# A change to a kernel

A Trainium2 kernel in raw Bass. Each change is traced through the code before it is run; then its result is given, and at the end why.

## The inputs

From the reference program:

~~~python
kernel_name = 'mk_conv_attn_hybrid_d2_conv_nchw256_r4_57004c'
~~~

The reference program's inputs, by name, type and shape:

~~~text
x: float32 [8, 64, 56, 56]
L0_conv_weight: float32 [64, 576]
L1_attn_Wq: float32 [64, 64]
L1_attn_bq: float32 [64]
L1_attn_Wk: float32 [64, 64]
L1_attn_bk: float32 [64]
L1_attn_Wv: float32 [64, 64]
L1_attn_bv: float32 [64]
L1_ffn_gate_w: float32 [64, 16]
L1_ffn_gate_b: float32 [16]
L1_ffn_w1: float32 [16, 64, 128]
L1_ffn_w2: float32 [16, 64, 128]
L1_ffn_w3: float32 [16, 128, 64]
~~~

## The kernel

This version passes the check below. Parts that the changes do not touch are left out, as marked.

~~~python
import concourse.bass as bass
from concourse import mybir
from contextlib import ExitStack
f32 = mybir.dt.float32
f32r = mybir.dt.float32r
i32 = mybir.dt.int32
u32 = mybir.dt.uint32
ALU = mybir.AluOpType
ACT = mybir.ActivationFunctionType
AX = mybir.AxisListType
BATCHES, CHANNELS, SIDE = 8, 64, 56
TOKENS = SIDE * SIDE
ROWS = 8
CHUNK = ROWS * SIDE
CHUNKS = TOKENS // CHUNK
ALL = BATCHES * CHUNKS
TILE = 112
PER = CHUNK // TILE
TILES = TOKENS // TILE
PAD = SIDE + 2
TAPS = 9
EXPERTS, HIDDEN, TOP = 16, 128, 2
SLOTS = 128
SORTED_MOST = TOP * TOKENS // SLOTS + EXPERTS - 1
SLICE = -(-SORTED_MOST // CHUNKS)
PAIRS = SLICE // 2
SORTED_TILES = SLICE * CHUNKS
DIGIT = EXPERTS.bit_length() - 1
LAST_PAIRS = -(-(SORTED_MOST - SLICE * (CHUNKS - 1)) // 2)
ALL_PAIRS = PAIRS * (CHUNKS - 1) + LAST_PAIRS
FX_PARTS = ((0, 3), (3, PAIRS))
# ... lines 32 to 58 stand in the diff
    engine.nop(nofuse=True)
class Link:
    def __init__(self, engine, sem, start):
        self.engine, self.sem, self.start, self.count = engine, sem, start, 0
    def __call__(self, instruction, apart=False):
        instruction.then_inc(self.sem, 1)
        self.count += 1
        (wait_apart if apart else type(self.engine).wait_ge)(self.engine, self.sem, ONE + self.start + self.count)
class At:
# ... lines 68 to 74 left out
    def index(self, stage):
        first = CHUNKS * self.u - LAG[stage] + (self.c if self.static else 1)
        last = first if self.static else first + CHUNKS - 3
        if last < 0:
            return 0
        if first >= ALL:
            return ALL
        return CHUNKS * self.u - LAG[stage] + self.c
    def active(self, stage):
# ... lines 84 to 87 left out
        first = CHUNKS * self.u - LAG[stage] + (self.c if self.static else 1)
        return 0 <= first < ALL
    def batch(self, stage):
        return (CHUNKS * self.u - LAG[stage] + (self.c if self.static else 1)) // CHUNKS
# ... lines 92 to 94 left out
        index = self.index("experts")
# ... lines 96 to 98 left out
    def chunk(self, stage):
        return self.index(stage) - CHUNKS * self.batch(stage)
def iterations(engine, body):
    for u in range(-2, BATCHES + 4):
        if u == -2:
            body(At(u, CHUNKS - 1))
        elif u < BATCHES + 3:
            for c in range(CHUNKS):
                body(At(u, c))
        else:
            body(At(u, 0))
# ... lines 110 to 116 stand in the diff
    out_v = out.rearrange("b c h w -> b c (h w)")
    ctx = ExitStack()
    with ctx:
        def sb(name, shape, dt=f32):
            return ctx.enter_context(nc.sbuf_tensor(name, shape, dt))
        def pb(name, shape, dt=f32):
            return ctx.enter_context(nc.psum_tensor(name, shape, dt))
        ident = sb("ident", [128, 128])
        pair_mean = sb("pair_mean", [128, 128])
        before = sb("before", [TILE, TILE])
# ... lines 127 to 132 left out
        not_first = sb("not_first", [TILE, EXPERTS * TILES])
        raw_w = sb("raw_w", [128, TAPS * CHANNELS])
        raw_a = sb("raw_a", [CHANNELS, 3, CHANNELS])
        wT = sb("wT", [128, TAPS, 128], f32r)
        wq_a = sb("wq_a", [CHANNELS, 2, CHANNELS])
        wk_a = sb("wk_a", [CHANNELS, 2, CHANNELS])
        wv_a = sb("wv_a", [CHANNELS, 2, CHANNELS])
# ... lines 140 to 147 stand in the diff
        x_st = sb("x_st", [128, CHUNK])
        gn_stats = sb("gn_stats", [128, CHUNKS, 6])
        gn_mv = sb("gn_mv", [128, 2])
        gn_mean, gn_d, gn_q, gn_e, gn_var, gn_rstd, gn_bias = [
# ... lines 152 to 160 left out
        ln2_s = sb("ln2_s", [TILE, 4, PER])
        ln_c = sb("ln_c", [TILE, PER, CHANNELS])
        ln2_c = sb("ln2_c", [TILE, PER, CHANNELS])
# ... lines 164 to 167 left out
        q_a = sb("q_a", [128, 2, CHUNK], f32r)
        q_b = sb("q_b", [128, 2, CHUNK], f32r)
        prob = [sb(f"prob{i}", [TILE, CHUNK]) for i in range(PROBS)]
        max_part = sb("max_part", [TILE, PER, CHUNKS])
        max_neg = sb("max_neg", [TILE, PER])
# ... lines 173 to 180 stand in the diff
        top8_i = sb("top8_i", [TILE, PER, 8], u32)
        top_f = sb("top_f", [TILE, PER, TOP])
        pick1 = sb("pick1", [TILE, EXPERTS, TILES])
        pick2 = sb("pick2", [TILE, EXPERTS, TILES])
# ... lines 185 to 187 left out
        picks = sb("picks", [TILE, EXPERTS, TILES])
        in_tile = sb("in_tile", [TILE, EXPERTS, TILES])
        upto = sb("upto", [TILE, EXPERTS, TILES])
        total_i = sb("total_i", [TILE, EXPERTS], i32)
        padded = sb("padded", [TILE, EXPERTS])
        run_end = sb("run_end", [TILE, EXPERTS])
        run_start = sb("run_start", [TILE, EXPERTS])
        tile_expert_f = sb("tile_expert_f", [TILE, SORTED_TILES])
        digit = sb("digit", [TILE, SLICE])
        digits = sb("digits", [TILE, CHUNKS, SLICE])
        code_f = sb("code_f", [TILE, CHUNKS, 2])
# ... lines 199 to 219 stand in the diff
        t_out = sb("t_out", [TILE, PER, 128])
        out_s = sb("out_s", [CHANNELS, CHUNK])
        ps_s = [pb(f"ps_s{i}", [128, 512]) for i in range(2)]
        ps_m = [pb(f"ps_m{i}", [128, 512]) for i in range(2)]
        ps_o = pb("ps_o", [128, 512])
        ps_x = pb("ps_x", [128, 512])
        ps_y = pb("ps_y", [128, 512])
        ps_z = pb("ps_z", [128, 512])
        started = ctx.enter_context(nc.semaphore("started"))
        names = """weights_in w12_in w_twice wt_done wt_ready w_link aug_link aug_ready qk_prod_done qk_hi_ready qk_ready consts pool_chain
            w12_link w12_ready image_in w3_in x_st_in stats_done gn_link gn_mean_ready gn_mean_done gn_dev_ready gn_var_done
            gn_var_ready gn_rstd_ready gn_scale_ready xh_in xg_ready xg_hi_ready xg_lo_ready border_ready
            conv_done xconv_ready tt_done tok_ready ln_link ln_var ln_rstd xn_link xn_ready xt_done
# ... lines 233 to 242 stand in the diff
        def cols(c):
            return bass.ds(c * CHUNK, CHUNK)
        def tiles(c):
            return bass.ds(c * PER, PER)
        def wide(ap, shape):
            return ap.to_broadcast(shape)
# ... lines 249 to 253 left out
        def _(sp):
            sp.wait_ge(started, 1)
            for half in range(2):
                for c in range(CHUNKS):
                    sp.dma_start(first_image[c][64 * half:64 * half + 64, :], x_v[0, :, c * CHUNK:(c + 1) * CHUNK])\
                        .then_inc(s["image_in"], 16)
            for half in range(2):
                sp.dma_start(raw_w[64 * half:64 * half + 64, :], conv_w).then_inc(s["weights_in"], 16)
            for m, w in enumerate((wq, wk, wv)):
                sp.dma_start(raw_a[:, m, :], w).then_inc(s["weights_in"], 16)
            for to, bias in ((wq_a[:, 0, 0:1], bq), (wk_a[:, 1, 0:1], bk), (wv_a[:, 0, 0:1], bv), (wv_a[:, 1, 0:1], bv)):
# ... lines 265 to 271 stand in the diff
                    sp.dma_start(xh[64 * half:64 * half + 64, rows, :].rearrange("p h w -> p (h w)"),
                                 x_v[b, :, bass.ds(first * SIDE, (rows.stop - rows.start) * SIDE)])\
                        .then_inc(s["xh_in"], 16)
            def load_slice(at, part):
                nxt = At(at.next_u, at.next_c) if at.static else None
                active, b, c, count = (at.active("experts"), at.batch("experts"), at.chunk("experts") + 1, PAIRS) \
                    if nxt is None else \
                    (nxt.active("experts"), nxt.batch("experts"), nxt.chunk("experts"), nxt.pair_count())
                first, last = FX_PARTS[part]
                if active and first < count:
                    if part == 0:
                        wait_apart(sp, s["scattered"], ZEROS + (b + 1) * (16 * TOP * TILES))
# ... lines 284 to 293 stand in the diff
                sp.dma_start(out_v[at.batch("combine"), :, cols(at.chunk("combine"))], out_s[:]).then_inc(s["stored"], 16)
            def body(at, following=None):
                if at.active("stats") and at.u > -2:
                    n = at.n + 2 * CHUNKS
                    wait_apart(sp, s["stats_done"], ONE + n)
                    for half in range(2):
                        sp.dma_start(x_st[64 * half:64 * half + 64, :], x_v[at.u + 2, :, cols(at.c)])\
                            .then_inc(s["x_st_in"], 16)
                if at.active("combine"):
                    k = at.index("combine")
                    wait_apart(sp, s["c_ready"], ONE + k)
                    sp.dma_start(tc[:].rearrange("p a c -> p (a c)"),
                                 kept[bass.ds(k, 1)].rearrange("a p c -> (a p) c")).then_inc(s["tc_in"], 16)
                if at.u == -2:
                    sp.wait_ge(s["stats_done"], ONE + CHUNKS)
                    sp.dma_start(w3s[:], w3.rearrange("e h c -> h e c")).then_inc(s["w3_in"], 16)
                    load_halo(0, 0, 0, slice(1, ROWS + 2), 0)
                if at.u == -1:
                    for pair in [at.c, at.c + 1] if at.static and at.c == CHUNKS - 1 else [at.c]:
                        wait_apart(sp, s["w12_ready"], ONE + pair)
                        for half in range(2):
                            for m, w in enumerate((w1, w2)):
                                sp.dma_start((th, up)[m][64 * half:64 * half + 64],
                                             w[bass.ds(pair * 2, 2)].rearrange("e c h -> c e h")).then_inc(s["w12_in"], 16)
                if at.active("post"):
                    r = at.index("post")
                    wait_apart(sp, s["o_used"], ONE + r + 1)
                    sp.dma_start(kept[bass.ds(r, 1)].rearrange("a p c -> (a p) c"),
                                 t_now[:].rearrange("p a c -> p (a c)")).then_inc(s["t_out_dma"], 16)
                if at.active("pre") and following is not None:
                    b, c, rows = following
# ... lines 325 to 331 left out
                if at.active("experts"):
                    many = 2 * at.pair_count()
                    wait_apart(sp, s["fy_ready"], ONE + at.pairs_before() + at.pair_count())
                    if at.batch("experts") >= 2:
                        wait_apart(sp, s["gathered"], ZEROS + (at.batch("experts") - 1) * (16 * TOP * TILES))
                    sp.dma_start(sorted_y[at.batch("experts") % 2][bass.ds(at.chunk("experts") * (SLICE * SLOTS), many * SLOTS)]
                                 .rearrange("(t p) c -> p t c", p=SLOTS), fy[:, 0:many, :]).then_inc(s["fy_out"], 16)
# ... lines 339 to 350 left out
            sp.wait_ge(s["stored"], ONE + 16 * ALL)
        @block.gpsimd
        def _(pool):
# ... lines 354 to 359 left out
            chain = Link(pool, s["pool_chain"], 0)
# ... lines 361 to 380 left out
            chain(g.memset(not_first[:], 1.0))
            chain(g.memset(not_first[:].rearrange("p (e t) -> p e t", t=TILES)[:, :, 0:1], 0.0))
            for part in (xg_hi, xg_lo):
                chain(g.memset(part[:].bitcast(f32), 0.0))
            for p in range(2):
                chain(g.memset(v_s[p][:, :, 0:1], 1.0))
            chain(g.memset(xn[:, :, :, 0:1].bitcast(f32), 1.0))
            chain(g.memset(wq_a[:, 1, 0:1], 0.0))
            chain(g.memset(wk_a[:, 0, 0:1], 0.0))
# ... lines 390 to 433 stand in the diff
            def norm2(at):
# ... lines 435 to 441 stand in the diff
                    wait_apart(pool, s["gn_var_ready"], ONE + at.u + 3)
                    g.tensor_tensor(gn_rstd[:], gn_var[:], minus_half[:, 0:1], ALU.pow).then_inc(s["gn_rstd_ready"], 1)
            iterations(pool, body)
        @block.scalar
        def _(act):
            a = nc.scalar
            act.wait_ge(started, 1)
            def normed(at):
                n, rows = at.index("pre"), halo(at)
                act.wait_ge(s["gn_scale_ready"], ONE + at.batch("pre") + 1)
# ... lines 452 to 455 left out
            def hold(at):
                wait_apart(act, s["o_used"], ONE + at.n)
                a.activation(tok_held[:], tok[:, tiles(at.c), :], ACT.Copy).then_inc(s["held"], 1)
            def tokens(at):
                n = at.index("pre")
                if at.attends:
                    act.wait_ge(s["held"], ONE + at.n + 1)
# ... lines 463 to 466 left out
            def turned(at):
                n = at.index("pre")
                act.wait_ge(s["xt_done"], ONE + n + 1)
                a.activation(k_a[at.batch("pre") % 2][:, cols(at.c)], ps_y[:, 0:CHUNK], ACT.Copy).then_inc(s["k_ready"], 1)
            def turned2(at):
                r = at.index("post")
                act.wait_ge(s["r_t_done"], ONE + r + 1)
                act.wait_ge(s["logit_done"], ONE + r)
                a.activation(xn2T[:], ps_y[:, 0:CHUNK], ACT.Copy).then_inc(s["r_t_ready"], 1)
            def gate_exp(at):
                r = at.index("post")
                act.wait_ge(s["gate_d_ready"], ONE + r + 1)
                act.wait_ge(s["gate_ready"], ONE + r)
                a.activation(gate_e[:], gate_d[:], ACT.Exp).then_inc(s["gate_e_ready"], 1)
            def combined(at):
                k = at.index("combine")
                act.wait_ge(s["c_t_done"], ONE + k + 1)
                act.wait_ge(s["stored"], ONE + k * 16)
                a.activation(out_s[:], ps_y[0:CHANNELS, 0:CHUNK], ACT.Copy).then_inc(s["out_ready"], 1)
            def expert(at, name, pair):
                f = at.pairs_before() + pair
# ... lines 488 to 494 stand in the diff
                    a.activation(th[:], ps_x[:].rearrange("p (t m h) -> p t m h", t=2, m=2)[:, :, 0, :],
                                 ACT.Tanh, scale=0.5).then_inc(s["th_ready"], 1)
                elif name == "turn":
                    act.wait_ge(s["ht_done"], ONE + f + 1)
                    act.wait_ge(s["y_done"], ONE + f)
                    a.activation(hidT[:], (ps_z if at.attends else ps_m[0])[:, 0:2 * SLOTS], ACT.Copy).then_inc(s["ht_ready"], 1)
                elif name == "down":
                    act.wait_ge(s["y_done"], ONE + f + 1)
                    if pair == 0:
                        act.wait_ge(s["fy_out"], ONE + at.index("experts") * 16)
                    a.activation(fy[:, 2 * pair:2 * pair + 2, :],
                                 (ps_x if at.attends else ps_m[1])[:, 0:2 * CHANNELS].rearrange("p (t c) -> p t c", c=CHANNELS),
                                 ACT.Copy, scale=0.5).then_inc(s["fy_ready"], 1)
# ... lines 508 to 517 left out
            def body(at):
                for i in range(TILES):
                    if at.attends:
                        act.wait_ge(s["s_done"], ONE + at.n * TILES + (i + 1))
                        a.activation(prob[(at.n * TILES + i) % PROBS][:], ps_s[i % 2][0:TILE, 0:CHUNK], ACT.Exp).then_inc(s["p_ready"], 1)
                    if i == Z_AFTER and at.active("post"):
                        act.wait_ge(s["pv_done"], ONE + at.index("post") * TILES + TILES)
                        act.wait_ge(s["outp_done"], ONE + at.index("post"))
                        a.activation(z_s[:], ps_o[:, 0:CHUNK], ACT.Copy).then_inc(s["z_ready"], 1)
# ... lines 527 to 537 left out
                    next_queries(0)
                    next_shift(0)
            iterations(act, body)
        @block.vector
# ... lines 542 to 548 stand in the diff
            hi = k_a[0][:, 0:512]
            minus = lambda m, many: raw_a[:, m, 0:1].to_broadcast([CHANNELS, many])
            for twin in range(2):
                v.tensor_tensor(wq_a[:, twin, KEYS], raw_a[:, 0, KEYS], minus(0, CHANNELS - 1), ALU.subtract)
                v.tensor_tensor(wk_a[:, twin, KEYS], raw_a[:, 1, KEYS], minus(1, CHANNELS - 1), ALU.subtract)
                last = v.tensor_tensor(wv_a[:, twin, KEYS], raw_a[:, 2, KEYS], minus(2, CHANNELS - 1), ALU.subtract)
            last.then_inc(s["aug_ready"], 1)
            for g in range(3):
# ... lines 557 to 561 left out
                many = min(4, TAPS - 4 * g)
                to = wT[:, 4 * g:4 * g + many, :].rearrange("p a b -> p (a b)")
                v.tensor_copy(to[0:64, :], ps_x[0:64, 0:128 * many])
                v.tensor_copy(hi[64:128, 0:128 * many], ps_x[64:128, 0:128 * many]).then_inc(s["w_link"], 1)
                dve.wait_ge(s["w_link"], ONE + g + 1)
                v.tensor_tensor(to[64:128, :], ps_x[64:128, 0:128 * many], hi[64:128, 0:128 * many].bitcast(f32),
                                ALU.subtract).then_inc(s["wt_ready"], 1)
                dve.wait_ge(s["wt_ready"], ONE + g + 1)
            dve.wait_ge(s["qk_prod_done"], ONE + 1)
            v.tensor_copy(w_out[:, 0:CHANNELS], ps_y[:, 128:128 + CHANNELS])
            v.tensor_scalar(qk_hi[:], ps_y[:, 0:128], 0.125, None, ALU.mult).then_inc(s["qk_hi_ready"], 1)
            dve.wait_ge(s["qk_hi_ready"], ONE + 1)
            v.scalar_tensor_tensor(out=qk_lo[:], in0=ps_y[:, 0:128], scalar=0.125, in1=qk_hi[:].bitcast(f32),
                                   op0=ALU.mult, op1=ALU.subtract).then_inc(s["qk_ready"], 1)
# ... lines 576 to 590 stand in the diff
                link(v.tensor_reduce(ln_s[:, 0, :], source, AX.X, ALU.add))
                link(v.tensor_scalar(ln_s[:, 1, :], ln_s[:, 0, :], 1.0 / CHANNELS, None, ALU.mult))
                link(v.tensor_tensor(ln_c[:], source, ln_s[:, 1, :].unsqueeze(2).to_broadcast([TILE, PER, CHANNELS]),
                                     ALU.subtract))
                link(v.tensor_tensor(ln_q[:], ln_c[:], ln_c[:], ALU.mult))
                link(v.tensor_reduce(ln_s[:, 1, :], ln_q[:], AX.X, ALU.add))
                v.tensor_scalar(ln_s[:, 2, :], ln_s[:, 1, :], 1.0 / CHANNELS, LN_EPS, ALU.mult, ALU.add)\
                    .then_inc(s[var_sem], 1)
            def stats(at):
                n = at.n + 2 * CHUNKS
                if at.u == -2:
                    dve.wait_ge(s["image_in"], ONE + CHUNKS * 32)
                    for c in range(CHUNKS):
                        v.bn_stats(gn_stats[:, c, :], first_image[c]).then_inc(s["stats_done"], 1)
                else:
                    dve.wait_ge(s["x_st_in"], ONE + (n - CHUNKS + 1) * 32)
                    v.bn_stats(gn_stats[:, bass.ds(at.c, 1), :].rearrange("p a b -> p (a b)"), x_st[:]).then_inc(s["stats_done"], 1)
# ... lines 608 to 621 left out
            def scale(b):
                link = Link(dve, s["gn_link"], b * 4 + 3)
                dve.wait_ge(s["gn_var_done"], ONE + b + 1)
                v.tensor_scalar(gn_var[:], ps_y[:, 1:2], GN_EPS, None, ALU.add).then_inc(s["gn_var_ready"], 1)
                dve.wait_ge(s["gn_rstd_ready"], ONE + b + 1)
                link(v.tensor_tensor(gn_q[:], gn_mean[:], gn_rstd[:], ALU.mult))
                v.tensor_scalar(gn_bias[:], gn_q[:], -1.0, None, ALU.mult).then_inc(s["gn_scale_ready"], 1)
            def normed(at):
                n, rows = at.index("pre"), halo(at)
# ... lines 631 to 633 left out
                v.tensor_copy(xg_hi[inner], xg_f[:, rows, :]).then_inc(s["xg_hi_ready"], 1)
# ... lines 635 to 649 left out
            def norm1(at):
# ... lines 651 to 653 left out
            def apply1(at):
# ... lines 655 to 670 left out
            def reduces(n, which):
                for m in which:
                    dve.wait_ge(s["max_done"], ONE + n * TILES + (m + 1))
                    v.tensor_reduce(max_part[:, m % PER, m // PER:m // PER + 1],
                                    ps_m[m % 2][0:TILE, 0:CHUNK], AX.X, ALU.max).then_inc(s["max_red"], 1)
# ... lines 676 to 679 left out
            def attended(at):
# ... lines 681 to 683 left out
                dve.wait_ge(s["held"], ONE + r + 1)
                o = ps_y[0:TILE, 0:PER * OCOLS].rearrange("p (t c) -> p t c", c=OCOLS)
                v.reciprocal(row_inv[:], o[:, :, CHANNELS]).then_inc(s["o_link"], 1)
                dve.wait_ge(s["o_link"], ONE + r + 1)
                for j in range(PER):
                    last = v.scalar_tensor_tensor(
                        out=t_now[:, j, :], in0=o[:, j, 0:CHANNELS], scalar=row_inv[:, j:j + 1],
# ... lines 691 to 700 stand in the diff
                layer_norm(Link(dve, s["ln2_link"], r * 5), t_now[:], "r_var", ln2_c, ln2_s)
# ... lines 702 to 713 stand in the diff
                link = Link(dve, s["r_link"], r * 4)
                v.tensor_tensor(logit[:], ps_y[0:TILE, 0:PER * EXPERTS].rearrange("p (t e) -> p t e", e=EXPERTS),
                                gate_bb[:].unsqueeze(1).to_broadcast([TILE, PER, EXPERTS]), ALU.add)\
                    .then_inc(s["logit_used"], 1)
                wait_apart(dve, s["logit_used"], ONE + r + 1)
# ... lines 719 to 723 left out
                v.tensor_tensor(gate_d[:], top8[:, :, 1], top8[:, :, 0], ALU.subtract).then_inc(s["gate_d_ready"], 1)
# ... lines 725 to 731 left out
            def gates_of(at):
                r, b, here = at.index("post"), at.batch("post"), tiles(at.chunk("post"))
                link = Link(dve, s["gates_link"], r * 2)
                dve.wait_ge(s["gate_e_ready"], ONE + r + 1)
# ... lines 736 to 743 left out
            def route_total(b, link):
                dve.wait_ge(s["total_done"], ONE + b + 1)
                v.tensor_copy(flat3(in_tile), ps_y[0:TILE, 0:EXPERTS * TILES]).then_inc(s["total_ready"], 1)
                dve.wait_ge(s["total_ready"], ONE + b + 1)
            def route_rank(b, link):
# ... lines 749 to 752 left out
                v.tensor_tensor(flat3(upto), flat3(upto), ps_y[0:TILE, 0:EXPERTS * TILES], ALU.add).then_inc(s["rank_ready"], 1)
# ... lines 754 to 765 left out
            def route_slots(b, link):
                v.tensor_copy(slot[:, b % 4, :, :], slot_f[:]).then_inc(s["slots_ready"], 1)
                dve.wait_ge(s["slots_ready"], ONE + b + 1)
            def route_experts(b, link, part):
# ... lines 770 to 775 left out
                if part == 4:
                    link(v.tensor_scalar(tile_expert_f[:], tile_expert_f[:], float(EXPERTS - 1), None, ALU.min))
                    link(v.tensor_tensor(digits[:], tile_expert_f[:].rearrange("p (a b) -> p a b", b=SLICE),
                                         digit[:].unsqueeze(1).to_broadcast([TILE, CHUNKS, SLICE]), ALU.mult))
                    for m, (first, last) in enumerate(FX_PARTS):
                        one = v.tensor_reduce(code_f[:, :, m], digits[:, :, 2 * first:2 * last], AX.X, ALU.add)
                    link(one)
                    v.tensor_copy(codes[:, b % 4, :, :], code_f[:]).then_inc(s["experts_ready"], 1)
            ROUTE = {15: route_total, 16: route_rank, 17: route_runs, 18: route_start, 19: lambda b, l: route_slot(b, l, 0),
                     20: lambda b, l: route_slot(b, l, 1), 21: route_slots,
                     **{22 + k: (lambda b, l, k=k: route_experts(b, l, k)) for k in range(5)}}
# ... lines 787 to 797 stand in the diff
                                           op0=ALU.add, op1=ALU.mult).then_inc(s["f_link"], 1)
                    dve.wait_ge(s["f_link"], ONE + f + 1)
                    dve.wait_ge(s["ht_done"], ONE + f)
                    v.tensor_tensor(hid[:], up[:], both[:, :, 1, :], ALU.mult).then_inc(s["hid_ready"], 1)
            def combine(at):
                k, b = at.index("combine"), at.batch("combine")
                dve.wait_ge(s["gathered"], ZEROS + (k + 1) * (16 * TOP * PER))
                dve.wait_ge(s["tc_in"], ONE + (k + 1) * 16)
                link = Link(dve, s["c_link"], k * 2)
                for m, got in enumerate((got1, got2)):
                    last = v.tensor_tensor(got[:], got[:], gates[:, b % 4, m, tiles(at.chunk("combine"))].unsqueeze(2)
                                           .to_broadcast([TILE, PER, CHANNELS]), ALU.mult)
                link(last)
                link(v.tensor_tensor(got1[:], got1[:], got2[:], ALU.add))
# ... lines 812 to 818 stand in the diff
                routes = at.static and at.c == 0 and at.active("post")
                b = at.batch("post")
                done = 0
                link = Link(dve, s["rt_link"], b * 25)
# ... lines 823 to 851 left out
        def _(pe):
# ... lines 853 to 855 left out
            twice = xg_f[:].rearrange("p h w -> p (h w)")
# ... lines 857 to 870 left out
            def maxima(n, u, which):
                for m in which:
# ... lines 873 to 881 left out
                    t.matmul(ps_m[m % 2][0:TILE, 0:CHUNK],
                             q_a[:, bass.ds(n % 2, 1), j * TILE:(j + 1) * TILE].rearrange("p a c -> p (a c)"),
                             k_a[u % 2][:, kb * CHUNK:(kb + 1) * CHUNK], start=True, stop=True).then_inc(s["max_done"], 1)
# ... lines 885 to 910 left out
            class Bank:
                def __init__(self):
                    self.readers = []
                def take(self, *readers):
                    for name, count in self.readers:
                        wait_apart(pe, s[name], ONE + count)
                    self.readers = list(readers)
            bank_x, bank_y, bank_z, bank_turn, bank_down = Bank(), Bank(), Bank(), Bank(), Bank()
# ... lines 919 to 927 left out
            def tokens(at):
# ... lines 929 to 943 left out
            def queries(n, u, c):
# ... lines 945 to 947 left out
                t.matmul(ps_y[:, 0:CHUNK], qk_lo[:], k_a[u % 2][:, cols(c)], start=False, stop=True).then_inc(s["q_done"], 1)
            def attended(at):
                r = at.index("post")
                bank_y.take(("o_used", r + 1))
                pe.wait_ge(s["z_ready"], ONE + r + 1)
                for j in range(PER):
                    last = t.matmul(ps_y[0:TILE, j * OCOLS:(j + 1) * OCOLS], z_s[:, j * TILE:(j + 1) * TILE], w_out[:],
                                    start=True, stop=True)
                last.then_inc(s["outp_done"], 1)
            def turned2(at):
                r = at.index("post")
# ... lines 959 to 965 stand in the diff
                bank_y.take(("logit_used", r + 1))
                for j in range(PER):
                    last = t.matmul(ps_y[0:TILE, j * EXPERTS:(j + 1) * EXPERTS], xn2T[:, j * TILE:(j + 1) * TILE],
                                    gate_s[:], start=True, stop=True)
                last.then_inc(s["logit_done"], 1)
            def combined(at):
                k = at.index("combine")
                bank_y.take(("out_ready", k + 1))
                wait_apart(pe, s["c_ready"], ONE + k + 1)
                for j in range(PER):
                    last = t.transpose(ps_y[:, j * TILE:(j + 1) * TILE], t_out[:, j, :], ident[0:TILE, 0:TILE])
                last.then_inc(s["c_t_done"], 1)
            def mean(at):
                if at.static and at.c == CHUNKS - 1:
# ... lines 980 to 982 left out
                    t.matmul(ps_y[:, 0:1], pair_mean[:], gn_mv[:, 0:1], start=True, stop=True).then_inc(s["gn_mean_done"], 1)
            def variance(at):
                if at.static and at.c == CHUNKS - 1:
                    b = at.u + 2
                    pe.wait_ge(s["gn_dev_ready"], ONE + b + 1)
                    t.matmul(ps_y[:, 1:2], pair_mean[:], gn_e[:], start=True, stop=True).then_inc(s["gn_var_done"], 1)
            flat_picks = picks[:].rearrange("p e t -> p (e t)")
            def route_total(b):
                bank_y.take(("total_ready", b + 1))
                pe.wait_ge(s["picks_ready"], ONE + b + 1)
                t.matmul(ps_y[0:TILE, 0:EXPERTS * TILES], ones[:], flat_picks, start=True, stop=True).then_inc(s["total_done"], 1)
            def route_rank(b):
                bank_y.take(("rank_ready", b + 1))
                t.matmul(ps_y[0:TILE, 0:EXPERTS * TILES], before[:], flat_picks, start=True, stop=True).then_inc(s["rank_done"], 1)
            picked = {}
            def expert(at, name, pair):
# ... lines 999 to 1011 stand in the diff
                    last.then_inc(s["fx_t_done"], 1)
                    for part, (first, last) in enumerate(FX_PARTS):
                        if pair == first:
                            code = pe.value_load(
                                codes[0:1, at.batch("experts") % 4, bass.ds(at.chunk("experts"), 1), part:part + 1]
                                .rearrange("p a b -> p (a b)"), min_val=0, max_val=EXPERTS ** (2 * (last - first)) - 1)
                            for j in range(2 * (last - first)):
# ... lines 1019 to 1030 stand in the diff
                    pe.wait_ge(s["hid_ready"], ONE + f + 1)
                    for j in range(2):
                        last = t.transpose((ps_z if at.attends else ps_m[0])[:, j * SLOTS:(j + 1) * SLOTS], hid[:, j, :],
                                           ident[:])
                    last.then_inc(s["ht_done"], 1)
                elif name == "down":
                    (bank_x if at.attends else bank_down).take(("fy_ready", f + 1))
                    pe.wait_ge(s["ht_ready"], ONE + f + 1)
# ... lines 1039 to 1042 left out
                    last.then_inc(s["y_done"], 1)
# ... lines 1044 to 1046 left out
            def body(at):
                pre, post, k = (at.index(n) for n in ("pre", "post", "combine"))
# ... lines 1049 to 1058 left out
                for i in range(TILES):
# ... lines 1060 to 1064 left out
                    first = i - 1 - GROUP
# ... lines 1066 to 1110 left out
~~~

## The check

Each version is built for the chip and then run in the instruction-level simulator with its race detector on. The run must end, and the outputs must be finite and agree with the reference within bounds. A version can fail by a data race, a semaphore race, a deadlock, NaN or inf, wrong values, a read of memory that it has not written, or a refusal by the build. The simulator fills memory that was never written with NaN and refuses most reads of bytes that still belong to an earlier tile. The race detector takes semaphore waits and drains, with what follows from them, as order. Queue order serves between TensorE's matmuls and transposes, except in the row-tile case below; on another engine it does not order a compute instruction's write after an earlier compute instruction's read, whatever the distance. It also counts as data races, when nothing orders them, two engines on one PSUM bank and 32-partition quadrant, reads included; two matmuls from different row tiles of one tiling mode into one bank and quadrant; and two Pool instructions in which different Q7 cores both read or both write the same 16 partitions, the cores being counted from each operand's start partition. A wait on an engine's compute instruction covers its earlier compute instructions. Most reads of SBUF or PSUM bytes last written under another tensor's name are refused, padding included.

## Change 1, to the kernel above

~~~diff
--- before.py
+++ after.py
@@ -32,27 +32,27 @@
 OCOLS = CHANNELS + 1
 GN_EPS, LN_EPS = 1e-5, 1e-5
 ONE = 1
-ZEROS = 16 * CHUNKS
+ZEROS = 2 * 16 * CHUNKS
 assert SLICE % 2 == 0 and TOKENS % CHUNK == 0 and 0 < LAST_PAIRS <= FX_PARTS[0][1]
 LAG = {"pre": -CHUNKS, "post": 1, "scatter": 1 + CHUNKS, "experts": 1 + 2 * CHUNKS, "combine": 1 + 3 * CHUNKS}
-STEPS = [(2, "pre", "normed"), (3, "scatter", "rows"),
+STEPS = [(2, "pre", "normed"),
          (4, "post", "attended"), (4, "post", "residual"), (4, "post", "norm2"), (4, "pre", "conv"), (4, "pre", "convolved"),
-         (6, "held", "hold"), (6, "post", "apply2"), (7, "pre", "tokens"), (8, "post", "turned2"), (8, "pre", "norm1"),
+         (6, "held", "hold"), (7, "pre", "tokens"), (7, "post", "apply2"), (8, "post", "turned2"), (8, "pre", "norm1"),
          (10, "post", "gate"), (11, "post", "picked"), (12, "post", "gate_exp"), (12, "pre", "apply1"),
          (13, "post", "gates"), (14, "pre", "turned"), (19, "combine", "combine"), (21, "combine", "combined"), (21, "stats", "stats"),
          (22, "stats", "mean"), (23, "stats", "deviation"), (24, "stats", "variance"), (25, "stats", "scale")]
 EXPERT_STEPS = sorted(
     (at + 5 * g, order, name, g) for g in range(PAIRS) for at, order, name in
-    ((1, 1, "fx"), (1, 2, "fx_low"), (3, 3, "hidden"), (3, 4, "gated"), (5, 0, "turn"), (7, 2, "down")))
+    ((1, 1, "fx"), (3, 3, "hidden"), (3, 4, "gated"), (5, 0, "turn"), (7, 2, "down")))
 EXPERT_STEPS_ALONE = sorted(
     (at + 4 * g, order, name, g) for g in range(PAIRS) for at, order, name in
-    ((0, 0, "fx"), (0, 1, "fx_low"), (3, 0, "hidden"), (3, 1, "gated"), (5, 0, "turn"), (8, 1, "down")))
+    ((0, 0, "fx"), (3, 0, "hidden"), (3, 1, "gated"), (5, 0, "turn"), (8, 1, "down")))
 NEXT_QUERIES = 0
 KEYS = slice(1, CHANNELS)
 MAX_FROM, MAX_TO = 2, 25
 GROUP = 4
 Z_AFTER = 2
-PROBS = 8
+PROBS = 6
 SHIFT = 26
 def wait_apart(engine, sem, value):
     engine.wait_ge(sem, value)
@@ -110,7 +110,7 @@
 def build(nc, x, conv_w, wq, bq, wk, bk, wv, bv, gate_w, gate_b, w1, w2, w3, out):
     def scratch(name, shape):
         return nc.dram_tensor(name, shape, f32, kind="Internal").ap()
-    sorted_x = [scratch(f"sorted_x{p}", (2 * ALL_PAIRS * SLOTS, CHANNELS)) for p in range(2)]
+    sorted_x = [scratch(f"sorted_x{p}", (2 * ALL_PAIRS * SLOTS, 2 * CHANNELS)) for p in range(2)]
     sorted_y = [scratch(f"sorted_y{p}", (2 * ALL_PAIRS * SLOTS, CHANNELS)) for p in range(2)]
     kept = scratch("kept", (ALL, TILE, PER * CHANNELS))
     x_v = x.rearrange("b c h w -> b c (h w)")
@@ -140,8 +140,7 @@
         qk_hi = sb("qk_hi", [128, 128], f32r)
         qk_lo = sb("qk_lo", [128, 128], f32r)
         w_out = sb("w_out", [128, OCOLS])
-        w_hi = sb("w_hi", [128, 2 * HIDDEN], f32r)
-        w12 = sb("w12", [128, EXPERTS, 2 * HIDDEN], f32r)
+        w12 = [sb(f"w12_{part}", [128, EXPERTS, 2 * HIDDEN], f32r) for part in ("hi", "lo")]
         w3s = sb("w3s", [HIDDEN, EXPERTS, CHANNELS])
         gate_s = sb("gate_s", [128, EXPERTS])
         gate_bb = sb("gate_bb", [TILE, EXPERTS])
@@ -173,8 +172,7 @@
         z_s = sb("z_s", [128, CHUNK])
         row_inv = sb("row_inv", [TILE, PER])
         t_now = sb("t_now", [TILE, PER, CHANNELS])
-        xn2 = sb("xn2", [TILE, TILES, CHANNELS])
-        xn2_now = sb("xn2_now", [TILE, PER, 128])
+        xn2 = sb("xn2", [TILE, TILES, 2, CHANNELS], f32r)
         xn2T = sb("xn2T", [128, CHUNK])
         logit = sb("logit", [TILE, PER, EXPERTS])
         top8 = sb("top8", [TILE, PER, 8])
@@ -199,21 +197,16 @@
         codes = sb("codes", [TILE, 4, CHUNKS, 2], i32)
         slot_f = sb("slot_f", [TILE, TOP, TILES])
         slot = sb("slot", [TILE, 4, TOP, TILES], u32)
-        row_now = sb("row_now", [TILE, PER, CHANNELS])
-        slot_to = sb("slot_to", [TILE, TOP, PER], u32)
-        slot_of = sb("slot_of", [TILE, TOP, PER], u32)
         fx = sb("fx", [SLOTS, SLICE, 2, CHANNELS])
-        fx_hi = sb("fx_hi", [128, 2 * SLOTS], f32r)
-        fx_lo = sb("fx_lo", [128, 2 * SLOTS], f32r)
+        fxT = sb("fxT", [128, 2 * SLOTS], f32r)
         th = sb("th", [SLOTS, 2, HIDDEN])
         up = sb("up", [SLOTS, 2, HIDDEN])
         hid = sb("hid", [SLOTS, 2, HIDDEN])
         hidT = sb("hidT", [HIDDEN, 2 * SLOTS])
         fy = sb("fy", [SLOTS, SLICE, CHANNELS])
-        first_st = sb("first_st", [128, 2 * CHUNK])
-        spare = (first_st[:], w3s[:].rearrange("p e c -> p (e c)"),
+        spare = (w3s[:].rearrange("p e c -> p (e c)"),
                  fx[:].rearrange("p t a c -> p (t a c)"))
-        first_image = [at[:, half * CHUNK:(half + 1) * CHUNK] for at in spare for half in range(2)] + [x_st[:]]
+        first_image = [at[:, half * CHUNK:(half + 1) * CHUNK] for at in spare for half in range(2)] + [z_s[:], xn2T[:], x_st[:]]
         got1 = sb("got1", [TILE, PER, CHANNELS])
         got2 = sb("got2", [TILE, PER, CHANNELS])
         tc = sb("tc", [TILE, PER, CHANNELS])
@@ -233,10 +226,10 @@
             q_done q_ready k_ready
             qa_ready max_done max_red maxneg_ready shiftT_done shift_ready s_done p_ready pv_done
             z_ready outp_done o_link o_used t_out_dma
-            ln2_link r_var r_rstd r_xn_ready r_t_done r_t_ready logit_done r_link gates_link logit_used gate_d_ready gate_e_ready
+            ln2_link r_var r_rstd xn2_link r_xn_ready r_t_done r_t_ready logit_done r_link gates_link logit_used gate_d_ready gate_e_ready
             gate_ready picks_ready total_done total_ready rank_done rank_ready rt_link slots_ready experts_ready
-            slot_to_ready row_ready held scattered fx_a_in fx_b_in fx_t_done fx_hi_ready fx_lo_ready h_done th_ready f_link hid_ready ht_done
-            ht_ready y_done fy_ready fy_out slot_of_ready gathered tc_in c_link c_ready c_t_done out_ready
+            held scattered fx_a_in fx_b_in fx_t_done fxT_ready h_done th_ready f_link hid_ready ht_done
+            ht_ready y_done fy_ready fy_out gathered tc_in c_link c_ready c_t_done out_ready
             stored""".split()
         s = {n: ctx.enter_context(nc.semaphore(n)) for n in names}
         block = ctx.enter_context(nc.Block())
@@ -265,7 +258,8 @@
                 sp.dma_start(to, bias.rearrange("(c a) -> c a", a=1)).then_inc(s["weights_in"], 16)
             sp.dma_start(gate_bb[:], gate_b.rearrange("(a c) -> a c", a=1).partition_broadcast(TILE)
                          .rearrange("p a c -> p (a c)")).then_inc(s["weights_in"], 16)
-            sp.dma_start(gate_s[0:CHANNELS, :], gate_w).then_inc(s["weights_in"], 16)
+            for half in range(2):
+                sp.dma_start(gate_s[64 * half:64 * half + 64, :], gate_w).then_inc(s["weights_in"], 16)
             def load_halo(b, c, first, rows, count):
                 wait_apart(sp, s["xconv_ready"], ONE + count)
                 for half in range(2):
@@ -284,10 +278,9 @@
                     if at.active("experts"):
                         wait_apart(sp, s["fx_t_done"], ONE + at.pairs_before() + min(last, at.pair_count()))
                     last = min(last, count)
-                    for twice in range(2):
-                        sp.dma_start(fx[:, 2 * first:2 * last, twice, :],
-                                     sorted_x[b % 2][bass.ds((c * SLICE + 2 * first) * SLOTS, 2 * (last - first) * SLOTS)]
-                                     .rearrange("(t p) c -> p t c", p=SLOTS)).then_inc((s["fx_a_in"], s["fx_b_in"])[part], 16)
+                    sp.dma_start(fx[:, 2 * first:2 * last, :, :].rearrange("p t a c -> p t (a c)"),
+                                 sorted_x[b % 2][bass.ds((c * SLICE + 2 * first) * SLOTS, 2 * (last - first) * SLOTS)]
+                                 .rearrange("(t p) c -> p t c", p=SLOTS)).then_inc((s["fx_a_in"], s["fx_b_in"])[part], 16)
             def store_out(at):
                 k = at.index("combine")
                 wait_apart(sp, s["out_ready"], ONE + k + 1)
@@ -390,44 +383,41 @@
             chain(g.memset(w_out[:], 0.0))
             for half in range(2):
                 chain(g.memset(w_out[64 * half:64 * half + 1, CHANNELS:OCOLS], 1.0))
-            chain(g.memset(gate_s[CHANNELS:128, :], 0.0))
-            chain(g.memset(xn2_now[:, :, CHANNELS:128], 0.0))
             chain(g.memset(t_out[:, :, CHANNELS:128], 0.0))
             chain(g.memset(fy[:], 0.0))
             g.memset(gn_q[:], 0.0).then_inc(s["consts"], 1)
             for p in range(2):
                 for c in range(CHUNKS):
                     many = min(SLICE, 2 * ALL_PAIRS - c * SLICE)
-                    g.dma_start(sorted_x[p][c * SLICE * SLOTS:(c * SLICE + many) * SLOTS]
-                                .rearrange("(t p) c -> p t c", p=SLOTS), fy[:, 0:many, :]).then_inc((s["scattered"], s["gathered"])[p], 16)
+                    for half in range(2):
+                        g.dma_start(sorted_x[p][c * SLICE * SLOTS:(c * SLICE + many) * SLOTS, half * CHANNELS:(half + 1) * CHANNELS]
+                                    .rearrange("(t p) c -> p t c", p=SLOTS), fy[:, 0:many, :])\
+                            .then_inc((s["scattered"], s["gathered"])[p], 16)
             pool.wait_ge(s["scattered"], ZEROS + 0)
             pool.wait_ge(s["gathered"], ZEROS + 0)
             def scatter(at):
                 m, b = at.index("scatter"), at.batch("scatter")
                 wait_apart(pool, s["slots_ready"], ONE + b + 1)
-                wait_apart(pool, s["scattered"], ZEROS + m * (16 * TOP * PER))
+                wait_apart(pool, s["r_xn_ready"], ONE + m + 1)
                 if b >= 2:
-                    wait_apart(pool, s["fx_a_in"], ONE + (b - 1) * CHUNKS * 32)
-                    wait_apart(pool, s["fx_b_in"], ONE + (b - 1) * (CHUNKS - 1) * 32)
-                g.tensor_copy(slot_to[:], slot[:, b % 4, :, tiles(at.chunk("scatter"))]).then_inc(s["slot_to_ready"], 1)
-                wait_apart(pool, s["slot_to_ready"], ONE + m + 1)
-                wait_apart(pool, s["row_ready"], ONE + m + 1)
-                for j in range(PER):
+                    wait_apart(pool, s["fx_a_in"], ONE + (b - 1) * CHUNKS * 16)
+                    wait_apart(pool, s["fx_b_in"], ONE + (b - 1) * (CHUNKS - 1) * 16)
+                for j in range(at.chunk("scatter") * PER, (at.chunk("scatter") + 1) * PER):
                     for k in range(TOP):
                         g.indirect_dma_start(
-                            out=sorted_x[b % 2], out_offset=bass.IndirectOffsetOnAxis(ap=slot_to[:, k, j:j + 1], axis=0),
-                            in_=row_now[:, j, :], in_offset=None).then_inc(s["scattered"], 16)
+                            out=sorted_x[b % 2], out_offset=bass.IndirectOffsetOnAxis(ap=slot[:, b % 4, k, j:j + 1], axis=0),
+                            in_=xn2[:, j, :, :].bitcast(f32).rearrange("p a c -> p (a c)"), in_offset=None).then_inc(s["scattered"], 16)
             def gather(at):
                 k, b = at.index("combine"), at.batch("combine")
                 wait_apart(pool, s["fy_out"], ONE + (b + 1) * CHUNKS * 16)
                 wait_apart(pool, s["c_ready"], ONE + k)
-                g.tensor_copy(slot_of[:], slot[:, b % 4, :, tiles(at.chunk("combine"))]).then_inc(s["slot_of_ready"], 1)
-                wait_apart(pool, s["slot_of_ready"], ONE + k + 1)
+                wait_apart(pool, s["slots_ready"], ONE + b + 1)
                 for j in range(PER):
+                    tile = at.chunk("combine") * PER + j
                     for m, got in enumerate((got1, got2)):
                         g.indirect_dma_start(
                             out=got[:, j, :], out_offset=None, in_=sorted_y[b % 2],
-                            in_offset=bass.IndirectOffsetOnAxis(ap=slot_of[:, m, j:j + 1], axis=0)).then_inc(s["gathered"], 16)
+                            in_offset=bass.IndirectOffsetOnAxis(ap=slot[:, b % 4, m, tile:tile + 1], axis=0)).then_inc(s["gathered"], 16)
             def norm1(at):
                 wait_apart(pool, s["ln_var"], ONE + at.index("pre") + 1)
                 g.tensor_tensor(ln_s[:, 3, :], ln_s[:, 2, :], minus_half[0:TILE, :], ALU.pow).then_inc(s["ln_rstd"], 1)
@@ -435,7 +425,7 @@
                 wait_apart(pool, s["r_var"], ONE + at.index("post") + 1)
                 g.tensor_tensor(ln2_s[:, 3, :], ln2_s[:, 2, :], minus_half[0:TILE, :], ALU.pow).then_inc(s["r_rstd"], 1)
             def body(at):
-                for stage, name in (("post", norm2), ("pre", norm1), ("combine", gather), ("scatter", scatter)):
+                for stage, name in (("scatter", scatter), ("post", norm2), ("pre", norm1), ("combine", gather)):
                     if at.active(stage):
                         name(at)
                 if at.active("stats") and at.static and at.c == CHUNKS - 1:
@@ -488,7 +478,7 @@
                 if name == "fx":
                     act.wait_ge(s["fx_t_done"], ONE + f + 1)
                     act.wait_ge(s["h_done"], ONE + f)
-                    a.activation(fx_hi[:], ps_z[:, 0:2 * SLOTS], ACT.Copy).then_inc(s["fx_hi_ready"], 1)
+                    a.activation(fxT[:], ps_z[:, 0:2 * SLOTS], ACT.Copy).then_inc(s["fxT_ready"], 1)
                 elif name == "hidden":
                     act.wait_ge(s["h_done"], ONE + f + 1)
                     act.wait_ge(s["hid_ready"], ONE + f)
@@ -542,7 +532,7 @@
         def _(dve):
             v = nc.vector
             dve.wait_ge(started, 1)
-            dve.wait_ge(s["weights_in"], ONE + 16 * 11)
+            dve.wait_ge(s["weights_in"], ONE + 16 * 12)
             dve.wait_ge(s["consts"], ONE + 1)
             taps = raw_w[:, 0:TAPS * CHANNELS].rearrange("p (c k) -> p k c", k=TAPS)
             twice = xg_f[:].rearrange("p h w -> p (h w)")[:, 0:512]
@@ -576,15 +566,10 @@
             def expert_weights(pair):
                 dve.wait_ge(s["w12_in"], ONE + (pair + 1) * 4 * 16)
                 for m, raw in enumerate((th, up)):
-                    to = w12[:, bass.ds(pair * 2, 2), m * HIDDEN:(m + 1) * HIDDEN]
-                    hi = w_hi[:].rearrange("p (e h) -> p e h", h=HIDDEN)
-                    v.tensor_copy(to[0:64], raw[0:64])
-                    v.tensor_copy(hi[64:128], raw[64:128]).then_inc(s["w12_link"], 1)
-                    dve.wait_ge(s["w12_link"], ONE + pair * 3 + 2 * m + 1)
-                    last = v.tensor_tensor(to[64:128], raw[64:128], hi[64:128].bitcast(f32), ALU.subtract)
-                    if m == 0:
-                        last.then_inc(s["w12_link"], 1)
-                        dve.wait_ge(s["w12_link"], ONE + pair * 3 + 2)
+                    hi, lo = [part[:, bass.ds(pair * 2, 2), m * HIDDEN:(m + 1) * HIDDEN] for part in w12]
+                    v.tensor_copy(hi, raw[:]).then_inc(s["w12_link"], 1)
+                    dve.wait_ge(s["w12_link"], ONE + pair * 2 + m + 1)
+                    last = v.tensor_tensor(lo, raw[:], hi.bitcast(f32), ALU.subtract)
                 last.then_inc(s["w12_ready"], 1)
                 dve.wait_ge(s["w12_ready"], ONE + pair + 1)
             def layer_norm(link, source, var_sem, ln_c, ln_s):
@@ -691,10 +676,6 @@
                         in1=tok_held[:, j, :],
                         op0=ALU.mult, op1=ALU.add)
                 last.then_inc(s["o_used"], 1)
-            def rows(at):
-                m = at.index("scatter")
-                dve.wait_ge(s["scattered"], ZEROS + m * (16 * TOP * PER))
-                v.tensor_copy(row_now[:], xn2[:, tiles(at.chunk("scatter")), :]).then_inc(s["row_ready"], 1)
             def norm2(at):
                 r = at.index("post")
                 dve.wait_ge(s["o_used"], ONE + r + 1)
@@ -702,12 +683,14 @@
             def apply2(at):
                 r = at.index("post")
                 if at.active("scatter"):
-                    dve.wait_ge(s["row_ready"], ONE + at.index("scatter") + 1)
+                    dve.wait_ge(s["scattered"], ZEROS + (at.index("scatter") + 1) * (16 * TOP * PER))
                 dve.wait_ge(s["r_rstd"], ONE + r + 1)
-                for to in (xn2[:, tiles(at.chunk("post")), :], xn2_now[:, :, 0:CHANNELS]):
-                    last = v.tensor_tensor(to, ln2_c[:], ln2_s[:, 3, :].unsqueeze(2).to_broadcast([TILE, PER, CHANNELS]),
-                                           ALU.mult)
-                last.then_inc(s["r_xn_ready"], 1)
+                link = Link(dve, s["xn2_link"], r * 2)
+                hi, lo = [xn2[:, tiles(at.chunk("post")), part, :] for part in range(2)]
+                link(v.tensor_tensor(ln2_c[:], ln2_c[:], ln2_s[:, 3, :].unsqueeze(2).to_broadcast([TILE, PER, CHANNELS]),
+                                     ALU.mult))
+                link(v.tensor_copy(hi, ln2_c[:]))
+                v.tensor_tensor(lo, ln2_c[:], hi.bitcast(f32), ALU.subtract).then_inc(s["r_xn_ready"], 1)
             def gate(at):
                 r, b, here = at.index("post"), at.batch("post"), tiles(at.chunk("post"))
                 dve.wait_ge(s["logit_done"], ONE + r + 1)
@@ -787,11 +770,7 @@
             route_links = {}
             def expert(at, name, pair):
                 f = at.pairs_before() + pair
-                if name == "fx_low":
-                    dve.wait_ge(s["fx_hi_ready"], ONE + f + 1)
-                    v.tensor_tensor(fx_lo[:], ps_z[:, 0:2 * SLOTS], fx_hi[:].bitcast(f32), ALU.subtract)\
-                        .then_inc(s["fx_lo_ready"], 1)
-                elif name == "gated":
+                if name == "gated":
                     dve.wait_ge(s["th_ready"], ONE + f + 1)
                     both = ps_x[:].rearrange("p (t m h) -> p t m h", t=2, m=2)
                     v.scalar_tensor_tensor(out=up[:], in0=th[:], scalar=1.0, in1=both[:, :, 0, :],
@@ -812,7 +791,7 @@
                 dve.wait_ge(s["c_t_done"], ONE + k)
                 v.tensor_tensor(t_out[:, :, 0:CHANNELS], tc[:], got1[:], ALU.add).then_inc(s["c_ready"], 1)
             events = {"normed": normed, "convolved": conv, "norm1": norm1,
-                      "apply1": apply1, "residual": attended, "rows": rows, "norm2": norm2, "apply2": apply2, "picked": gate,
+                      "apply1": apply1, "residual": attended, "norm2": norm2, "apply2": apply2, "picked": gate,
                       "gates": gates_of, "combine": combine,
                       "stats": stats, "deviation": last_of_image(deviation), "scale": last_of_image(scale)}
             def body(at):
@@ -959,7 +938,7 @@
                 bank_y.take(("r_t_ready", r + 1))
                 wait_apart(pe, s["r_xn_ready"], ONE + r + 1)
                 for j in range(PER):
-                    last = t.transpose(ps_y[:, j * TILE:(j + 1) * TILE], xn2_now[:, j, :], ident[0:TILE, 0:TILE])
+                    last = t.transpose(ps_y[:, j * TILE:(j + 1) * TILE], xn2[:, at.chunk("post") * PER + j, :, :].bitcast(f32).rearrange("p a c -> p (a c)"), ident[0:TILE, 0:TILE])
                 last.then_inc(s["r_t_done"], 1)
             def gate(at):
                 r = at.index("post")
@@ -999,13 +978,13 @@
                 f = at.pairs_before() + pair
                 if name == "fx":
                     if pair == FX_PARTS[0][0]:
-                        pe.wait_ge(s["fx_a_in"], ONE + (at.index("experts") + 1) * 32)
+                        pe.wait_ge(s["fx_a_in"], ONE + (at.index("experts") + 1) * 16)
                     if pair == FX_PARTS[1][0]:
-                        pe.wait_ge(s["fx_b_in"], ONE + (at.batch("experts") * (CHUNKS - 1) + at.chunk("experts") + 1) * 32)
+                        pe.wait_ge(s["fx_b_in"], ONE + (at.batch("experts") * (CHUNKS - 1) + at.chunk("experts") + 1) * 16)
                     if pair == 0:
                         pe.wait_ge(s["w3_in"], ONE + 16)
                         pe.wait_ge(s["experts_ready"], ONE + at.batch("experts") + 1)
-                    bank_z.take(("fx_lo_ready", f + 1))
+                    bank_z.take(("fxT_ready", f + 1))
                     for j in range(2):
                         last = t.transpose(ps_z[:, j * SLOTS:(j + 1) * SLOTS],
                                            fx[:, 2 * pair + j, :, :].rearrange("p a b -> p (a b)"), ident[:])
@@ -1019,12 +998,12 @@
                                 picked[2 * first + j] = (code >> (j * DIGIT)) & (EXPERTS - 1)
                 elif name == "hidden":
                     bank_x.take(("hid_ready", f + 1))
-                    pe.wait_ge(s["fx_lo_ready"], ONE + f + 1)
+                    pe.wait_ge(s["fxT_ready"], ONE + f + 1)
                     for j in range(2):
-                        for part in (fx_hi, fx_lo):
-                            last = t.matmul(ps_x[:, j * 2 * HIDDEN:(j + 1) * 2 * HIDDEN], part[:, j * SLOTS:(j + 1) * SLOTS],
-                                            w12[:, bass.ds(picked[2 * pair + j], 1), :].rearrange("p a b -> p (a b)"),
-                                            start=(part is fx_hi), stop=(part is fx_lo))
+                        for part in range(2):
+                            last = t.matmul(ps_x[:, j * 2 * HIDDEN:(j + 1) * 2 * HIDDEN], fxT[:, j * SLOTS:(j + 1) * SLOTS],
+                                            w12[part][:, bass.ds(picked[2 * pair + j], 1), :].rearrange("p a b -> p (a b)"),
+                                            start=(part == 0), stop=(part == 1))
                     last.then_inc(s["h_done"], 1)
                 elif name == "turn":
                     (bank_z if at.attends else bank_turn).take(("ht_ready", f + 1))
~~~

### Trace

1. Hunks in order.
   - Constants: ZEROS 112→224, PROBS 8→6. STEPS drops "rows" and moves apply2. EXPERT_STEPS drops "fx_low".
   - DRAM: sorted_x rows go 64→128 columns.
   - Weights: w_hi and w12 become w12_hi and w12_lo.
   - xn2 becomes [112,28,2,64] f32r; xn2_now goes.
   - row_now, slot_to, slot_of, fx_hi, fx_lo and first_st go. fxT comes, and z_s and xn2T hold first-image chunks.
   - Semaphores: xn2_link and fxT_ready are new; slot_to_ready, row_ready, slot_of_ready, fx_hi_ready and fx_lo_ready go.
   - SP: gate_s loaded in halves; one fx DMA per part.
   - Pool: two memsets go, zeroing by halves; scatter loses its `scattered` wait and its copy; gather loses its copy; scatter moves first in the body.
   - ACT: writes fxT.
   - DVE: weights_in 12, new expert_weights and apply2; rows and fx_low go.
   - PE: turned2 and hidden read the new operands, and fx has new waits.

2. Constants. SORTED_MOST = 49+15 = 64, SLICE 10, PAIRS 5, LAST_PAIRS 2, PER 4, TILES 28. Zeroing issues 7 chunks × 2 halves × 16 = 224 per parity, equal to ZEROS. weights_in is 2+3+4+1+2 = 12 DMAs, and DVE waits `ONE + 16 * 12`. No other wait on weights_in is printed.

3. Is every gate_s row written? The halves write 0:64 and 64:128. The transposed xn2 has hi on rows 0–63 and lo on 64–127, so gate_s on both halves gives (hi+lo)·gate. In `hidden`, fxT holds hi and lo, and the w12 parts give (hi+lo)(w_hi+w_lo). Flags: `start=(part == 0)`, one group per j in disjoint columns, closed before the next. The values hold.

4. fx counts. Part a has 7 loads per batch, part b 6 (the last chunk has 2 pairs, and 3 < 2 is false). Each load now gives 16. PE waits `(index+1) * 16`, and scatter waits `(b-1)*CHUNKS*16` and `(b-1)*(CHUNKS-1)*16`. These agree.

5. expert_weights: two links per pair, target pair*2+m+1, so pair 0 gives 1 and 2, and pair 7 gives 15 and 16. xn2_link: two calls per r with start r*2. Both match. In apply2, ln2_c is rewritten in place with equal patterns, and each reader follows a link. The next norm2's write of ln2_c comes after DVE waited `logit_done`, which PE gives only after `r_xn_ready`.

6. first_image: w3s (1024 wide) gives 2 chunks, fx (1280) gives 2, then z_s, xn2T and x_st at 448 each, seven in all. The names match their readers, and z_s and xn2T are rewritten only by the post stage, long after the stats.

7. prob with 6 buffers. From `first = i - 1 - GROUP`, group 0–3 appears to be consumed at i=5. Buffer 0 is rewritten at i=6 after `s_done`, which covers earlier TensorE work in order. i=10 reuses buffer 4, whose group is taken at i=9. The exact issue lines are left out; six equals GROUP+2.

8. Space: added are 16384 (w12), 7168 (xn2) and 1024 (fxT). Removed are 1024, 2048, 1024, 64, 2048, 3584 and 3584. Net growth is about 11 KiB; the total cannot be formed from the printed lines.

9. Slot lifetime. Pool DMAs now read `slot[:, b % 4, ...]` directly. Batch b's last gather is at iteration 7b+28, and DVE combine there waits `gathered`. route_slots(b+4) runs at u=b+5, later on DVE. Closed by that wait.

10. xn2 lifetime. At iteration n, post is r=n-1 and scatter is m=n-8, the same chunk. apply2 waits `scattered >= ZEROS + (m+1)*128` before overwriting tiles that scatter m reads. Can the count be filled by anything else? The old Pool wait `ZEROS + m * (16 * TOP * PER)` held scatter m until all earlier ones had landed, and it is gone. What now keeps scatter m+1 from being issued before DVE has passed this wait?

11. A middle trip, n=20. Pool issues scatter(12), then norm2, then norm1, which waits `ln_var`. DVE gives ln_var in norm1 at step 8, after apply2 at step 7. So scatter(13), in the next body, follows DVE's wait. Steady state is ordered, by way of norm1.

12. The tail. pre has index n+7 and is inactive from n=49, while post runs to n=56. At n=49 Pool does scatter(41), norm2 (r_var, from DVE step 4, before apply2), no norm1, then gather(27). Gather waits `c_ready >= ONE + 27`, given by combine of iteration 48, and fy_out, already given for batch 3. Then n=50: scatter(42) waits slots_ready for batch 6, r_xn_ready 43 (given in iteration 43) and fx counts of batch 4. The route to slots_ready needs checking.

13. route_slots for batch 6 runs at u=7, c=0, that is n=49, at i=21, after apply2 of n=49. So scatter(42) does wait for DVE past apply2(49). The first open trip is therefore n=50: scatter(42), norm2(50), gather(28), whose fy_out needs batch 4's experts, ended at n=49. Then scatter(43) at n=51 needs only slots_ready 7 (met), r_xn_ready 44 (met) and fx counts (met). Nothing there follows DVE's apply2(50), which waits `scattered >= 224 + 43*128 = 5728`.

14. The eight DMAs of scatter 42 and those of scatter 43 may be in flight together on one semaphore. The Trainium skill's DMA page states that each engine's completion is separate and that with two DMAs in flight on one semaphore a wait can pass before the first has fully landed; order on one queue is not completion. So increments of scatter 43 can meet the wait meant for scatter 42, and apply2 may overwrite xn2 while a scatter still reads it. The same holds for n=51..55.

15. SP's load of batch 5 waits for 42 scatters, and scatter 42 is held by step 13, so that wait is sound. Batch 6's last scatter is m=48 at n=56, and scatter 49 at n=57 waits slots_ready for batch 7, given after apply2(56). Sound as well.

16. No hang shows: scatter n stands first in Pool's body and needs only earlier work. Weighing: arithmetic, counts and lifetimes hold, and steady state is ordered through ln_var. The drain phase n=50..55 leaves `scattered` with a wait that two scatters' increments can meet. The forecast is a semaphore race there, with some doubt over whether left-out lines order it.

Verdict before the run: it fails with a semaphore race (chance of passing: 42 in 100).

### Result

The version failed with a semaphore race.

~~~text
SemaphoreRace: DVE (I-22619) waits for semaphore $183 scattered >= 5728, which can be met by Pool (I-4413) (incremented it to 5616), Pool (I-4416) (incremented it to 5632), Pool (I-4419) (incremented it to 5648), Pool (I-4422) (incremented it to 5664), Pool (I-4425) (incremented it to 5680), Pool (I-4428) (incremented it to 5696), Pool (I-4431) (incremented it to 5712), Pool (I-4434) (incremented it to 5728) and also by Pool (I-4425) (incremented it to 5680), Pool (I-4428) (incremented it to 5696), Pool (I-4431) (incremented it to 5712), Pool (I-4434) (incremented it to 5728), Pool (I-4478) (incremented it to 5744), Pool (I-4481) (incremented it to 5760), Pool (I-4484) (incremented it to 5776), Pool (I-4487) (incremented it to 5792): on hardware the wait may pass after either.
~~~

## Trying a fix

Steps 13 and 14 found it: 5616 to 5728 are scatter 42's eight increments, 5744 to 5792 are four of scatter 43. The removed Pool wait set it off. Restoring it orders each scatter after all counted increments, and needs no tail exception, unlike a wait on `r_xn_ready`.

~~~diff
--- before.py
+++ after.py
@@ -399,4 +399,5 @@
                 m, b = at.index("scatter"), at.batch("scatter")
                 wait_apart(pool, s["slots_ready"], ONE + b + 1)
+                wait_apart(pool, s["scattered"], ZEROS + m * (16 * TOP * PER))
                 wait_apart(pool, s["r_xn_ready"], ONE + m + 1)
                 if b >= 2:
~~~

Before scatter 43, Pool waits for 224 + 43 * 128 = 5728, so its increments follow every one that DVE's wait counts; the same holds for each m. Scatter 0 waits only for 224. Pool's wait needs nothing but DMAs already issued, so no cycle arises. The `gathered` stream is already held by `c_ready`. The remaining doubt is a second fault hidden by this report, likely in left-out waits or in buffer reuse; it weighs less than the closed order. Chance of passing: 80 in 100.

The patched version passed the check.

The run confirms that the restored wait closes the race in this check; the patched version was not run on a chip. It cures the fault: only scatter 42's increments can now meet its count. It gives up the overlap of successive scatters in the drain iterations, where they were free to overlap. Waiting there for `r_xn_ready` of the previous `apply2`, while `post` still runs, would be another place to mend.

## Why change 1 failed

For a wait for at least a count, an increment that it does not count is safe when it is ordered after the wait, or after the increments that the wait counted. For DMA increments of one size, as here, it races when it is ordered after neither. The Trainium skill's DMA page gives the ground: a DMA's engines finish independently, and two DMAs in flight on one semaphore can fill each other's count.

Before the change, Pool's own wait supplied the second order in every iteration, with or without `pre`. Scatter's wait for `row_ready` supplied the first order too, since DVE gave it in `rows` only after its own wait on `scattered`. The change dropped both, so the lost Pool wait alone does not explain the race; restoring it is enough, because either order is.

A chip could be harmed (not run), since `apply2` overwrites the `xn2` tiles of chunk 0 that scatter 42 may still be reading.

The trace in hindsight. The forecast was right. Steps 10 to 14 decided it and hold: the lost Pool wait, the `ln_var` order that ends with `pre`, and the first open trip. The trace's count and its two scatters match the message.

Step 7 rested on left-out TensorE lines and a guess ("appears to be consumed"), and step 8 could form no space total. The patched version keeps `PROBS = 6` and the larger buffers, so both doubts are settled for the check. The doubt in step 16, that left-out lines might order the scatters, is settled by the message. The trace named no second fault, and the run of the patched version showed none.

To carry over. When a change drops the wait that keeps successive DMA groups on one semaphore apart, check what else holds the next group back, either until the consumer's wait has passed or until the increments that this wait counts have arrived. Check it also in the drain iterations, where a stage that gave the order by chance has stopped.
